# A change to a kernel

A Trainium2 kernel in raw Bass. Each change is traced through the code before it is run; then its result is given, and at the end why.

## The inputs

The reference program's inputs, by name, type and shape:

~~~text
L0_attn_x: float32 [4, 2048, 256]
L0_attn_W_in: float32 [256, 264]
L0_attn_b_in: float32 [264]
L0_attn_W_g: float32 [264, 8]
L0_attn_b_g: float32 [8]
L0_attn_W_out: float32 [264, 256]
L0_attn_b_out: float32 [256]
L0_ffn_wg: float32 [32, 256]
L0_ffn_w1: float32 [32, 256, 256]
L0_ffn_w2: float32 [32, 256, 256]
L0_ffn_w3: float32 [32, 256, 256]
L0_ffn_sw1: float32 [256, 256]
L0_ffn_sw2: float32 [256, 256]
L0_ffn_sw3: float32 [256, 256]
~~~

## The kernel

This version passes the check below. Parts that the changes do not touch are left out, as marked.

~~~python
import concourse.bass as bass
from concourse import mybir
from contextlib import ExitStack
F32 = mybir.dt.float32
F32R = mybir.dt.float32r
BF16 = mybir.dt.bfloat16
I32 = mybir.dt.int32
U32 = mybir.dt.uint32
ALU = mybir.AluOpType
ACT = mybir.ActivationFunctionType
X = mybir.AxisListType.X
P = 128
D = 256
KD = D // P
B, S = 4, 2048
N = B * S
TILES = N // P
GT = 4
GN = GT * P
GROUPS = N // GN
SD = 8
E = 32
EG = 8
KEEP_GROUPS = 4
K = 4
CAP = int(1.25 * N * K / E)
PAIR = 2 * P
PAIRS = CAP // PAIR - 1
STRIDE = CAP + PAIR
LOGIT_ROW = 64
GATE_COLS = LOGIT_ROW + E
NORM_CHUNKS = ((0,), (1,), (2, 3), (4, 5, 6, 7), (8, 9, 10, 11), (12, 13, 14, 15))
ROW = D + 1 + E
TOK = D
WCOL = D + 1
FAR = 65536.0
CHUNK = 2
CHUNKS = TILES // CHUNK
SLOTS = 4
POOL_ADDS = range(13, CHUNKS - 1, 2)
A_PAIRS = N // PAIR
EPS_LN = 1e-5
EPS_W = 1e-9
MARKER = -8.0
MARK = 8.0
SCATTERS = 16 * GT * K
NORM_STEPS = 4
ROUTE_STEPS = 32
def build(nc, x, w_in, b_in, w_g, b_g, w_out, b_out, wg, w1, w2, w3, sw1, sw2, sw3, out):
    ctx = ExitStack()
    with ctx:
        def sb(name, shape, dt=F32):
            return ctx.enter_context(nc.sbuf_tensor(name, shape, dt))
        def bank(name):
            return ctx.enter_context(nc.psum_tensor(name, [P, 512], F32))
        def sem(name):
            return ctx.enter_context(nc.semaphore(name))
        slot_rows = nc.dram_tensor("slot_rows", (E * STRIDE, ROW), F32).ap()
        y_dram = nc.dram_tensor("y_sum", (N, D), F32).ap()
# ... lines 60 to 73 left out
        before = sb("before", [P, P], BF16)
        ones = sb("ones", [P, P], BF16)
        first_row = sb("first_row", [1, E], BF16)
        first_row_f = sb("first_row_f", [P, E])
        row_limit = sb("row_limit", [P, E])
        iota_f = sb("iota_f", [P, E])
# ... lines 80 to 107 left out
        with ExitStack() as first_phase:
            def sb_first(name, shape, dt=F32R):
                return first_phase.enter_context(nc.sbuf_tensor(name, shape, dt))
# ... lines 111 to 138 left out
        def carve(parts, n):
            at[0] += n
            return scratch[0:parts, at[0] - n:at[0]]
# ... lines 142 to 159 left out
        def bank_tiles(c):
            return banks[c % len(banks)][:, :].rearrange("p (t c) -> p t c", t=CHUNK)
# ... lines 162 to 191 left out
        state_high2 = sem("state_high2")
        state_low = sem("state_low")
        h1_ready = sem("h1_ready")
        h3_ready = sem("h3_ready")
        silu_ready = sem("silu_ready")
        act_ready = sem("act_ready")
        acth_ready = sem("acth_ready")
        actl_ready = sem("actl_ready")
        down_ready = sem("down_ready")
        z_ready = sem("z_ready")
        z_stored = sem("z_stored")
# ... lines 203 to 217 left out
        count_step = sem("count_step")
        counts_ready = sem("counts_ready")
        zero_ready = sem("zero_ready")
        raw_loaded = [sem(f"raw_loaded{n}") for n in range(3)]
# ... lines 222 to 224 left out
        row_loaded = [sem(f"row_loaded{n}") for n in range(len(row_in))]
        meta_taken = sem("meta_taken")
        y_ready = sem("y_ready")
        added = [sem(f"added{n}") for n in range(PAIRS + 1)]
# ... lines 229 to 236 left out
        LOADS = 12
        def weight_view(w):
            return w.rearrange("(k p) n -> p k n", p=P)
        def raw_view(n):
            return raw[:, n, :].rearrange("p (k n) -> p k n", k=KD)
# ... lines 242 to 249 left out
        def tail_tokens(c):
            return slice(CHUNK * P * c, CHUNK * P * (c + 1))
        def tail_tiles(c):
            return slice(CHUNK * c, CHUNK * (c + 1))
        def y_buf(c):
            flat, part = y_homes[c]
            return flat[:, part * CHUNK * D:(part + 1) * CHUNK * D].rearrange("p (t c) -> p t c", t=CHUNK)
        def is_zero(v):
            return isinstance(v, int) and v <= 0
        def norm_chunk(g):
            return next(n for n, groups in enumerate(NORM_CHUNKS) if g in groups)
        def norm_cols(chunk):
            groups = NORM_CHUNKS[chunk]
            return slice(groups[0] % SLOTS * GT, (groups[-1] % SLOTS + 1) * GT)
        def norm_column(g):
            return g % SLOTS * GT
        def tile_cols(a, t):
            return a[:, :].rearrange("p (k t c) -> p k t c", k=KD, t=2)[:, :, t, :]
        def region(i):
            return slice(i * PAIR, i * PAIR + PAIR)
        def expert_loop(eng, section):
            section(0, 0, True)
            with eng.Fori(0, E // 2 - 1) as i:
                section(i * 2 + 1, 1, False)
                section(i * 2 + 2, 0, False)
            section(E - 1, 1, False)
        def next_fills(e, slot):
            return e + 1 + (slot == PAIRS - 1)
        def adds_done(e, slot):
            return 32 * e + 16 * (slot == 0)
        def adds_before(e, slot):
            return adds_done(e - (slot == 0), slot)
        class PairCounter:
            def __init__(self, eng, name):
                self.eng, self.pairs, self.fifths = eng, eng.alloc_register(name + "_pair"), \
                    eng.alloc_register(name + "_fifth")
                eng.reg_mov(self.pairs, 0)
                eng.reg_mov(self.fifths, 0)
                self.flags, self.flag = eng.alloc_register(name + "_flags"), eng.alloc_register(name + "_flag")
            def load_flags(self):
                low = self.eng.value_load(flags[0:1, 0:1], min_val=0, max_val=2 ** (E // 2) - 1)
                high = self.eng.value_load(flags[0:1, E // 2:E // 2 + 1], min_val=0, max_val=2 ** (E // 2) - 1)
                self.eng.reg_mov(self.flags, high)
                self.eng.reg_mul(self.flags, self.flags, 2 ** (E // 2))
                self.eng.reg_add(self.flags, self.flags, low)
            def next_flag(self):
                self.eng.reg_alu(self.flag, self.flags, 1, ALU.bitwise_and)
                self.eng.reg_alu(self.flags, self.flags, 1, ALU.logical_shift_right)
                return self.eng.snap(self.flag)
            def now(self):
                return self.eng.snap(self.pairs)
            def fifths_now(self):
                return self.eng.snap(self.fifths)
            def next(self, slot):
                self.eng.reg_add(self.pairs, self.pairs, 1)
                if slot == PAIRS:
                    self.eng.reg_add(self.fifths, self.fifths, 1)
        def slots(eng, count, body):
            for slot in range(PAIRS):
                body(slot)
            with eng.If(count.next_flag() > 0):
                body(PAIRS)
        @block.sync
        def _(sp):
            def load_x(g):
                if g >= SLOTS:
                    sp.wait_ge(x_loaded[g % SLOTS], 16 * (g // SLOTS))
                sp.dma_start(x_all[:, GT * g:GT * g + GT, :],
                             x_flat[GN * g:GN * g + GN, :].rearrange("(t p) c -> p t c", p=P)
                             ).then_inc(x_loaded[g % SLOTS], 16)
# ... lines 320 to 325 left out
            for n, w in enumerate((sw1, sw3, sw2)):
                sp.dma_start(raw_view(n), weight_view(w)).then_inc(raw_loaded[n], 16)
            for g in range(2, GROUPS):
                load_x(g)
            with sp.Fori(0, A_PAIRS) as q:
                sp.wait_ge(z_ready, 2 * q + 2)
                sp.dma_start(y_dram[bass.ds(q * PAIR, PAIR), :].rearrange("(t p) c -> p t c", p=P),
                             yw[:, :, :]).then_inc(z_stored, 16)
            def load_raw(e, n):
                sp.wait_ge(wh_ready, 3 * e + 1 + n)
                sp.wait_ge(wl_ready, 3 * e + 1 + n)
                sp.dma_start(raw_view(n), (w1, w3, w2)[n][bass.ds(e, 1), :, :].rearrange("a (k p) n -> p (a k) n", p=P)
                             ).then_inc(raw_loaded[n], 16)
            zeros = sp.alloc_register("sp_zeros")
            sp.reg_mov(zeros, 0)
            def store_zeros(e):
                n = sp.value_load(n_rows[0:1, bass.ds(e, 1)], min_val=0, max_val=CAP)
                stores = sp.value_load(n_zeros[0:1, bass.ds(e, 1)], min_val=1, max_val=PAIRS)
                with sp.Fori(0, stores) as j:
                    row = nc.s_assert_within(e * STRIDE + n + j * PAIR, 0, E * STRIDE - PAIR,
                                             skip_runtime_bounds_check_because="the last store starts before the "
                                             "fifth pair, or there is one store, behind at most CAP rows")
                    sp.dma_start(slot_rows[bass.ds(row, PAIR), :].rearrange("(t p) c -> p t c", p=P),
                                 zero_rows).then_inc(zeros_stored, 16)
                    sp.reg_add(zeros, zeros, 16)
            sp.wait_ge(state_low, A_PAIRS)
            sp.wait_ge(state_high2, A_PAIRS)
            sp.wait_ge(dispatch_ready, GROUPS)
            for n in range(3):
                load_raw(0, n)
            sp.wait_ge(counts_ready, 1)
            sp.wait_ge(zero_ready, 1)
            store_zeros(0)
            for n in range(SLOTS):
                sp.wait_ge(scattered[n], 16 + SCATTERS * (GROUPS // SLOTS))
            taken, transposed = sp.alloc_register("sp_taken"), sp.alloc_register("sp_transposed")
            sp.reg_mov(taken, 0)
            sp.reg_mov(transposed, A_PAIRS)
            def load_rows(e, j, buf, free=True, zeros_too=False):
                if free:
                    sp.reg_add(taken, taken, 1)
                    sp.reg_add(transposed, transposed, 1)
                this_taken, this_transposed, stored = sp.snap(taken), sp.snap(transposed), sp.snap(zeros)
                if zeros_too:
                    sp.wait_ge(zeros_stored, stored)
                if free:
                    sp.wait_ge(xt_ready, this_transposed)
                    sp.wait_ge(meta_taken, this_taken)
                sp.dma_start(row_in[buf], slot_rows[bass.ds(e * STRIDE + j * PAIR, PAIR), :]
                             .rearrange("(t p) c -> p t c", p=P)).then_inc(row_loaded[buf], 16)
            def section(e, ahead):
                fifth = sp.value_load(has_fifth[0:1, bass.ds(e, 1)], min_val=0, max_val=1)
                def next_first(buf):
                    if ahead:
                        load_rows(e + 1, 0, buf, zeros_too=True)
                    else:
                        load_rows(0, 0, buf)
                with sp.If(fifth > 0):
                    load_rows(e, PAIRS, PAIRS - 1)
                    next_first(PAIRS)
                with sp.If(fifth < 1):
                    next_first(PAIRS - 1)
                if ahead:
                    for n in range(3):
                        if ahead > 1:
                            load_raw(e + 2, n)
                            if n == 0:
                                store_zeros(e + 2)
                        load_rows(e + 1, n + 1, n)
            load_rows(0, 0, PAIRS - 1, False, zeros_too=True)
            for n in range(3):
                load_rows(0, n + 1, n, False)
# ... lines 398 to 404 left out
            for _ in range(PAIRS):
                sp.reg_add(taken, taken, 1)
                sp.reg_add(transposed, transposed, 1)
            taken_all, transposed_all = sp.snap(taken), sp.snap(transposed)
            sp.wait_ge(xt_ready, transposed_all)
            sp.wait_ge(meta_taken, taken_all)
            for c in range(CHUNKS):
                if c in POOL_ADDS:
                    sp.wait_ge(out_ready_pool, POOL_ADDS.index(c) + 1)
                else:
                    sp.wait_ge(out_ready, sum(n not in POOL_ADDS for n in range(c + 1)))
                sp.dma_start(out_flat[tail_tokens(c), :].rearrange("(t p) c -> p t c", p=P),
                             s_all[:, tail_tiles(c), :]).then_inc(out_stored, 16)
            sp.wait_ge(out_stored, 16 * CHUNKS)
        @block.gpsimd
        def _(pool):
            pool.memset(ident[:, :], 0.0).then_inc(consts_ready, 1)
            pool.memset(before[:, :], 0.0).then_inc(consts_ready, 1)
            pool.memset(ones[:, :], 1.0).then_inc(consts_ready, 1)
            pool.iota(first_row_f[:, :], [[STRIDE, E]], 0, 0, allow_small_or_imprecise_dtypes=True).then_inc(consts_ready, 1)
            pool.iota(row_limit[:, :], [[STRIDE, E]], CAP, 0, allow_small_or_imprecise_dtypes=True).then_inc(consts_ready, 1)
            pool.iota(iota_f[:, :], [[1, E]], 0, 0, allow_small_or_imprecise_dtypes=True).then_inc(consts_ready, 1)
            pool.iota(token[:, :], [[P, TILES]], 0, 1, allow_small_or_imprecise_dtypes=True).then_inc(consts_ready, 1)
            pool.wait_ge(consts_ready, 7)
            pool.affine_select(out=ident[:, :], in_=ident[:, :], compare_op=ALU.not_equal, fill=1.0, base=0,
                               pattern=[[-1, P]], channel_multiplier=1).then_inc(consts_ready, 1)
            pool.affine_select(out=before[:, :], in_=before[:, :], compare_op=ALU.is_ge, fill=1.0, base=0,
                               pattern=[[-1, P]], channel_multiplier=1).then_inc(consts_ready, 1)
            slot_bound = pool.to_reg(E * STRIDE - 1)
            token_bound = pool.to_reg(N - 1)
            def hold(sm, value):
                pool.wait_ge(sm, value)
                pool.sem_inc(held, 1)
            for n in range(SLOTS):
                pool.dma_start(primer[0:1, :], wg[n:n + 1, 0:1]).then_inc(scattered[n], 16)
                pool.wait_ge(scattered[n], 16)
            for g in range(GROUPS):
                slot = g % SLOTS
                hold(dispatch_ready, g + 1)
                for t in range(GT):
                    for k in range(K):
                        pool.indirect_dma_start(
                            slot_rows, bass.IndirectOffsetOnAxis(dest_idx[slot][:, t, k:k + 1], 0),
                            rows[slot][:, t, :], None, bounds_check=slot_bound, oob_is_err=False
                        ).then_inc(scattered[slot], 16)
            pool.wait_ge(z_stored, 16 * A_PAIRS)
            pool.dma_start(primer[0:1, :], wg[0:1, 0:1]).then_inc(added[PAIRS], 16)
            pool.dma_start(primer[1:2, :], wg[0:1, 0:1]).then_inc(added[0], 16)
            count = PairCounter(pool, "pool")
            def add_pair(slot):
                p = count.now()
                buf = slot
                for t in range(2):
                    hold(y_ready, 2 * p + t + 3)
                    pool.indirect_dma_start(
                        y_dram, bass.IndirectOffsetOnAxis(y_idx[:, buf, t:t + 1], 0), y_out[buf][:, t, :], None,
                        bounds_check=token_bound, oob_is_err=False, compute_op=ALU.add).then_inc(added[buf], 16)
                count.next(slot)
            def all_added(e):
                for slot in range(PAIRS):
                    pool.wait_ge(added[slot], adds_done(e, slot))
                pool.wait_ge(added[PAIRS], 32 * count.fifths_now() + 16)
            def section(e, w_slot, is_first):
                def body(slot):
                    if not (is_first and slot == 0):
                        add_pair(slot)
                    if slot == 0 and not is_first:
                        all_added(e)
                slots(pool, count, body)
            pool.wait_ge(counts_ready, 1)
            count.load_flags()
            expert_loop(pool, section)
            add_pair(0)
            all_added(E)
            pool.sem_inc(held, 1)
            hold(xh_ready, count.now() + (A_PAIRS + 1))
            hold(xl_ready, count.now() + (A_PAIRS + 1))
            for c in range(CHUNKS):
                pool.dma_start(y_buf(c), y_dram[tail_tokens(c), :].rearrange("(t p) c -> p t c", p=P)
                               ).then_inc(y_loaded[c], 16)
            for c in POOL_ADDS:
                pool.wait_ge(gated, c + 1)
# ... lines 487 to 489 left out
        def _(pe):
# ... lines 491 to 512 left out
            for m in range(KD):
                for j in range(KD):
                    mm(yb[:, m * SD:m * SD + SD], s_wint[:, j, m * P:m * P + P], s_wg[:, j, :], start=(j == 0), stop=False)
                mm(yb[:, m * SD:m * SD + SD], s_wint8[:, m * P:m * P + P], s_wg8, start=False, stop=True)
            for j in range(KD):
                mm(gb[0:SD, 0:1], s_wg[:, j, :], s_bin[:, j:j + 1], start=(j == 0), stop=False)
            mm(gb[0:SD, 0:1], s_wg8, b_in_state[:, :], start=False, stop=True)
            for j in range(KD):
                mm(ls[0][0:1, 0:D], s_bin[:, j:j + 1], s_wout[:, j, :], start=(j == 0), stop=False)
            mm(ls[0][0:1, 0:D], s_one, s_bout, start=False, stop=True).then_inc(setup_pe, 1)
            def transposes(rows_t):
                for k in range(KD):
                    for t in range(2):
                        last = nc.tensor.transpose(xt[:, k * PAIR + t * P:k * PAIR + t * P + P],
                                                   rows_t[:, t, k * P:k * P + P], ident[:, :])
                last.then_inc(xt_ready, 1)
            def up(p, wts, cols, between=None):
                pe.wait_ge(xh_ready, p + 1)
                pe.wait_ge(xl_ready, p + 1)
                for n, (dst, taken, made) in enumerate(((h1, silu_ready, h1_ready), (h3, act_ready, h3_ready))):
                    if not is_zero(p):
                        pe.wait_ge(taken, p)
                    for m in range(KD):
# ... lines 536 to 542 left out
                    ins.then_inc(made, 1)
                    if n == 0 and between is not None:
                        between()
            def down(p, wts, taken):
                for sm, v in taken:
                    if not is_zero(v):
                        pe.wait_ge(sm, v)
                for t in range(2):
                    pe.wait_ge(acth_ready, 2 * p + t + 1)
                    pe.wait_ge(actl_ready, 2 * p + t + 1)
                    for k in range(KD):
                        c = k * PAIR + t * P
                        dst = yb[:, t * D:t * D + D]
                        mm(dst, acth[:, c:c + P], wts[:, 4, k, :], start=(k == 0), stop=False)
                        mm(dst, acth[:, c:c + P], wts[:, 5, k, :], start=False, stop=False)
                        ins = mm(dst, actl[:, c:c + P], wts[:, 4, k, :], start=False, stop=(k == KD - 1))
                ins.then_inc(down_ready, 1)
            def positions(g):
                pe.wait_ge(chosen_ready, g + 1)
                pe.wait_ge(seen_ready, g + 1)
                if not is_zero(g):
                    pe.wait_ge(pos_taken, g)
                for t in range(GT):
                    mm(pos[:, t, :], before[:, :], chosen[:, t, :], start=True, stop=False)
                    for u in range(t):
                        mm(pos[:, t, :], ones[:, :], chosen[:, u, :], start=False, stop=False)
                    mm(pos[:, t, :], ones[:, :], seen[:, :], start=False, stop=False)
                    ins = mm(pos[:, t, :], ones[0:1, :], first_row[:, :], start=False, stop=True)
                ins.then_inc(pos_ready, 1)
            def s_inputs(p):
# ... lines 573 to 582 left out
            def add_states(p, i):
                pe.wait_ge(state_high2, p + 1)
                pe.wait_ge(state_low, p + 1)
                for t in range(2):
                    cols = slice(i * PAIR + t * P, i * PAIR + t * P + P)
                    mm(ls[t][:, 0:D], state_hl[:, cols], wo[:, :], start=False, stop=True).then_inc(ls_ready, 1)
            def transpose_tokens(p):
                pe.wait_ge(xn_ready, 2 * p + 2)
                if p > 0:
                    pe.wait_ge(xh_ready, p)
                    pe.wait_ge(xl_ready, p)
                    pe.wait_ge(lg_taken, p)
                transposes(rows[p // 2 % SLOTS][:, p % 2 * 2:p % 2 * 2 + 2, :])
            def gate_inputs(p):
                pe.wait_ge(xh_ready, p + 1)
                pe.wait_ge(xl_ready, p + 1)
                if p > 0:
                    pe.wait_ge(tanh_ready, p)
                    pe.wait_ge(gated_in, p)
                    pe.wait_ge(lt_ready, p)
                cols = region(p % 2)
                dst = gb[0:GATE_COLS, 0:PAIR]
                for k in range(KD):
# ... lines 606 to 609 left out
            def logit_transposes(p):
                pe.wait_ge(lt_ready, p + 1)
                for t in range(2):
                    last = nc.tensor.transpose(xt[:, t * E:t * E + E], logits_t[:, t * P:t * P + P], ident[0:E, 0:E])
                last.then_inc(lg_ready, 1)
            transpose_tokens(0)
            pe.wait_ge(setup_act, SETUP_ACT)
            pe.wait_ge(setup_dve, SETUP_DVE)
            gate_inputs(0)
            s_inputs(0)
            logit_transposes(0)
            pe.wait_ge(wh_ready, 3)
            pe.wait_ge(wl_ready, 3)
            for p in range(A_PAIRS):
                g, i = divmod(p, 2)
                has_next = p < A_PAIRS - 1
                if has_next:
                    transpose_tokens(p + 1)
                if p == 0:
                    pe.wait_ge(bias_moved, 16)
                add_states(p, i)
                def meanwhile():
                    if has_next:
                        gate_inputs(p + 1)
                    if p > 0:
                        down(p - 1, w_hl[1], [(z_ready, 2 * p - 2)])
                    if has_next:
                        logit_transposes(p + 1)
                    if i == 1:
                        positions(g)
                up(p, w_hl[1], region(i), meanwhile)
                if has_next:
                    s_inputs(p + 1)
            down(A_PAIRS - 1, w_hl[1], [(z_ready, 2 * A_PAIRS - 2)])
            pe.wait_ge(seen_ready, GROUPS + 1)
            mm(cnt, ones[:, :], seen[:, :], start=True, stop=True).then_inc(cnt_ready, 1)
            count = PairCounter(pe, "pe")
            def look_ahead(q, buf, fills):
                pe.wait_ge(row_loaded[buf], fills * 16)
                pe.wait_ge(xh_ready, q + A_PAIRS)
                pe.wait_ge(xl_ready, q + A_PAIRS)
                transposes(row_in[buf])
            def down_before(q, wts):
                down(q + (A_PAIRS - 1), wts, [(y_ready, q * 2)])
            look_ahead(0, PAIRS - 1, 1)
            pe.wait_ge(z_ready, 2 * A_PAIRS)
            pe.wait_ge(counts_ready, 1)
            count.load_flags()
            def section(e, w_slot, is_first):
                def body(slot):
                    q = count.now()
                    fills = count.fifths_now() + 1 if slot == PAIRS else next_fills(e, slot)
                    up(q + A_PAIRS, w_hl[w_slot], bass.ds((q % 2) * PAIR, PAIR),
                       lambda: look_ahead(q + 1, slot, fills))
                    if slot > 0:
                        down_before(q, w_hl[w_slot])
                    elif not is_first:
                        down_before(q, w_hl[1 - w_slot])
                    count.next(slot)
                pe.wait_ge(wh_ready, e * 3 + 6)
                pe.wait_ge(wl_ready, e * 3 + 6)
                slots(pe, count, body)
            expert_loop(pe, section)
            down_before(count.now(), w_hl[1])
        @block.scalar
        def _(sc):
            av = nc.scalar.activation
            n_setup = [0]
            def done(ins):
                n_setup[0] += 1
                ins.then_inc(setup_act, 1)
            sc.dma_start(s_wg, w_g[0:D, :].rearrange("(k p) c -> p k c", p=P)).then_inc(small_loaded, 16)
            sc.dma_start(s_wg8, w_g[D:D + SD, :]).then_inc(small_loaded, 16)
            sc.dma_start(s_bin, b_in[0:D].rearrange("(k p) -> p k", p=P),
                           allow_slow_non_contiguous=True).then_inc(small_loaded, 16)
            sc.dma_start(b_in_state[:, :], b_in[D:D + SD].rearrange("(p a) -> p a", a=1)).then_inc(small_loaded, 16)
            sc.dma_start(s_bg, b_g.rearrange("(p a) -> p a", a=1)).then_inc(small_loaded, 16)
            sc.dma_start(s_bout, b_out.rearrange("(a p) -> a p", a=1)).then_inc(small_loaded, 16)
            def norm_sd(chunk):
                sc.wait_ge(var_ready, chunk + 1)
                cols = norm_cols(chunk)
                av(sd[:, cols], sd[:, cols], ACT.Sqrt).then_inc(sd_ready, 1)
            def normalise(g, tiles):
                slot = g % SLOTS
                sc.wait_ge(norm_ready, norm_chunk(g) + 1)
                if g >= SLOTS:
                    sc.wait_ge(scattered[slot], g // SLOTS * SCATTERS + 16)
                for t in tiles:
                    c = norm_column(g) + t
                    av(rows[slot][:, t, 0:D], x_all[:, g * GT + t, :], ACT.Identity, bias=shift[:, c:c + 1],
                       scale=rstd[:, c:c + 1]).then_inc(xn_ready, 1)
# ... lines 701 to 718 left out
            def split_high(wts, loads, matrices=range(3)):
                for n in matrices:
                    sc.wait_ge(raw_loaded[n], loads)
                    av(wts[:, 2 * n, :, :], raw_view(n), ACT.Copy).then_inc(wh_ready, 1)
            assert n_setup[0] == SETUP_ACT
            def exps(g):
                sc.wait_ge(centred, g + 1)
                av(ex[:, :, :], ex[:, :, :], ACT.Exp).then_inc(exp_ready, 1)
            def take_s(p):
                for t in range(2):
                    sc.wait_ge(ls_ready, 2 * p + t + 1)
                    av(s_all[:, 2 * p + t, :], ls[t][:, 0:D], ACT.Copy).then_inc(ls_taken, 1)
            def take_logits_t(p):
                sc.wait_ge(gb_ready, p + 1)
                if p > 0:
                    sc.wait_ge(lg_ready, p)
                av(logits_t[:, :], gb[LOGIT_ROW:GATE_COLS, 0:PAIR], ACT.Copy).then_inc(lt_ready, 1)
            def take_logits(p):
                g, i = divmod(p, 2)
                sc.wait_ge(lg_ready, p + 1)
                if g > 0:
                    sc.wait_ge(centred, g)
                av(logits[:, 2 * i:2 * i + 2, :], xt[:, 0:2 * E].rearrange("p (t e) -> p t e", t=2), ACT.Copy
                   ).then_inc(lg_taken, 1)
            def xhigh(p, cols, wait=None):
                sc.wait_ge(xt_ready, p + 1)
                if wait is not None:
                    sc.wait_ge(*wait)
                av(xh[:, :, cols], xt[:, :].rearrange("p (k t) -> p k t", k=KD), ACT.Copy).then_inc(xh_ready, 1)
            def silu(p):
                sc.wait_ge(h1_ready, p + 1)
                if not is_zero(p):
                    sc.wait_ge(actl_ready, 2 * p)
                av(act[:, :], h1[:, :], ACT.Silu).then_inc(silu_ready, 1)
            def act_high(p):
                sc.wait_ge(act_ready, p + 1)
                if not is_zero(p):
                    sc.wait_ge(down_ready, p)
                for t in range(2):
                    av(tile_cols(acth, t), tile_cols(act, t), ACT.Copy).then_inc(acth_ready, 1)
            def take_z(p):
                sc.wait_ge(down_ready, p + 1)
                if not is_zero(p):
                    sc.wait_ge(z_stored, 16 * p)
                for t in range(2):
                    av(yw[:, t, :], yb[:, t * D:t * D + D], ACT.Copy).then_inc(z_ready, 1)
            def gates(p):
                sc.wait_ge(gb_ready, p + 1)
                if is_zero(p):
                    sc.wait_ge(wl_ready, 3)
                else:
# ... lines 770 to 775 left out
            def states_high(p, i):
                sc.wait_ge(states_ready, p + 1)
                if not is_zero(p - 1):
                    sc.wait_ge(ls_ready, 2 * p - 2)
                av(state_hl[0:SD, region(i)], states[:, region(i)], ACT.Copy).then_inc(state_high, 1)
                av(state_hl[64:64 + SD, region(i)], states[:, region(i)], ACT.Copy).then_inc(state_high2, 1)
            xhigh(0, region(0))
            split_high(w_hl[1], 16)
            sc.wait_ge(setup_dve, SETUP_DVE)
            sc.dma_start(wo[97:98, :].bitcast(F32), bias_low).then_inc(bias_moved, 16)
            take_logits_t(0)
            gates(0)
            take_logits(0)
            normalise(0, range(2, 4))
            states_high(0, 0)
            for p in range(A_PAIRS):
                g, i = divmod(p, 2)
                has_next = p < A_PAIRS - 1
                if has_next:
                    xhigh(p + 1, region(1 - i), (h3_ready, p) if p > 0 else None)
                take_s(p)
                silu(p)
                if has_next:
                    take_logits_t(p + 1)
                    gates(p + 1)
                    take_logits(p + 1)
                if i == 0:
                    exps(g)
                    if g in (0, 2, 6, 10):
                        norm_sd(norm_chunk(g + 2))
                if has_next:
                    states_high(p + 1, 1 - i)
                if g < GROUPS - 1:
                    normalise(g + 1, range(2 * i, 2 * i + 2))
                if p > 0:
                    take_z(p - 1)
                act_high(p)
            take_z(A_PAIRS - 1)
            split_high(w_hl[0], 32)
            av(warm[:, :], iota_f[0:1, 0:1], ACT.Silu)
            count = PairCounter(sc, "act")
            xhigh(A_PAIRS, region(0), (h3_ready, A_PAIRS - 1))
            sc.wait_ge(counts_ready, 1)
            count.load_flags()
            def section(e, w_slot, is_first):
                def body(slot):
                    q = count.now()
                    p = q + A_PAIRS
                    silu(p)
                    xhigh(p + 1, bass.ds(((q + 1) % 2) * PAIR, PAIR), (h3_ready, p))
                    act_high(p)
                    if slot < 3 and not (isinstance(e, int) and e == E - 1):
                        if slot == 0:
                            sc.wait_ge(down_ready, p)
                        split_high(w_hl[1 - w_slot], e * 16 + 48, (slot,))
                    count.next(slot)
                slots(sc, count, body)
            expert_loop(sc, section)
            for c in range(CHUNKS):
                sc.wait_ge(y_loaded[c], 16)
                if c >= len(banks):
                    sc.wait_ge(gated, c + 1 - len(banks))
                av(bank_tiles(c), y_buf(c), ACT.Silu).then_inc(silu_y, 1)
        @block.vector
        def _(ve):
            v = nc.vector
            n_const = [0]
            def const(ins):
                n_const[0] += 1
                ins.then_inc(dve_consts, 1)
            const(v.memset(s_one, 1.0))
            const(v.memset(wo[:, :].bitcast(F32), 0.0))
            for values, n in ((g_max, EG), (g_top, 8), (masked, E), (e_top, 8)):
                const(v.memset(values[:, :, n:n + 4], MARKER))
            const(v.memset(wgh[:, :, :].bitcast(F32), 0.0))
            const(v.memset(wgl[:, :, :].bitcast(F32), 0.0))
            const(v.memset(state_hl[0:96, :].bitcast(F32), 0.0))
            const(v.memset(state_hl[96:P, :].bitcast(F32), 1.0))
            ve.wait_ge(consts_ready, 9)
            const(v.tensor_copy(first_row[:, :], first_row_f[0:1, :]))
            assert n_const[0] == DVE_CONSTS
            v.memset(seen[:, :], 0.0).then_inc(seen_ready, 1)
            def settled(sm, value, n=0):
                ve.wait_ge(sm, value)
                v.memset(pad[:, n:n + 1], 0.0)
            def statistics(g):
                ve.wait_ge(x_loaded[g % SLOTS], g // SLOTS * 16 + 16)
                if g > 0:
                    ve.wait_ge(mean_ready, g * GT)
                for t in range(GT):
                    v.bn_stats(stats[:, t, :], x_all[:, g * GT + t, :]).then_inc(stats_ready, 1)
                settled(stats_ready, g * GT + GT, 1)
                for t in range(GT):
                    v.bn_aggr(mean_var[:, norm_column(g) + t, :], stats[:, t, :]).then_inc(mean_ready, 1)
            def variances(chunk):
                cols = norm_cols(chunk)
                ve.wait_ge(mean_ready, (NORM_CHUNKS[chunk][-1] + 1) * GT)
                v.tensor_scalar(sd[:, cols], mean_var[:, cols, 1], EPS_LN, None, ALU.add).then_inc(var_ready, 1)
            def norm_link(ins, value):
                ins.then_inc(norm_step, 1)
                ve.wait_ge(norm_step, value)
            def norm_prepare(chunk):
                half_var, rstd0, newton = s_norm if chunk < 3 else norm_scratch
                cols, done = norm_cols(chunk), chunk * NORM_STEPS
                ve.wait_ge(sd_ready, chunk + 1)
                v.tensor_scalar(half_var[:, cols], mean_var[:, cols, 1], -0.5, -0.5 * EPS_LN, ALU.mult, ALU.add)
                norm_link(v.reciprocal(rstd0[:, cols], sd[:, cols]), done + 1)
                norm_link(v.tensor_tensor(newton[:, cols], rstd0[:, cols], rstd0[:, cols], ALU.mult), done + 2)
                v.tensor_tensor(newton[:, cols], newton[:, cols], half_var[:, cols], ALU.mult).then_inc(norm_step, 1)
            def norm_finish(chunk):
                half_var, rstd0, newton = s_norm if chunk < 3 else norm_scratch
                cols, done = norm_cols(chunk), chunk * NORM_STEPS
                ve.wait_ge(norm_step, done + 3)
                if chunk > 2:
                    ve.wait_ge(xn_ready, NORM_CHUNKS[chunk][0] * GT)
                norm_link(v.scalar_tensor_tensor(rstd[:, cols], newton[:, cols], 1.5, rstd0[:, cols], ALU.add, ALU.mult),
                          done + 4)
                v.scalar_tensor_tensor(shift[:, cols], mean_var[:, cols, 0], -1.0, rstd[:, cols], ALU.mult, ALU.mult
                                       ).then_inc(norm_ready, 1)
# ... lines 895 to 897 left out
            def done(ins):
                n_setup[0] += 1
                ins.then_inc(setup_dve, 1)
            norm_prepare(0)
            norm_finish(0)
            ve.wait_ge(setup_pe, 1)
            done(v.tensor_copy(s_wint8, pb[0:SD, 0:D]))
            statistics(1)
            variances(1)
            ve.wait_ge(setup_act, 5)
            done(v.tensor_tensor(wgl[:, :, LOGIT_ROW:GATE_COLS], h1[:, 0:KD * E].rearrange("p (k e) -> p k e", k=KD),
                                 wgh[:, :, LOGIT_ROW:GATE_COLS].bitcast(F32), ALU.subtract))
            done(v.tensor_tensor(wgl[:, :, 32:40], s_win[:, :, D:D + SD], wgh[:, :, 32:40].bitcast(F32), ALU.subtract))
            done(v.tensor_tensor(wo[64:64 + SD, :], s_wout8, wo[0:SD, :].bitcast(F32), ALU.subtract))
            ve.wait_ge(setup_pe, 3)
            done(v.tensor_scalar(gate_bias[:, :], gb[0:SD, 0:1], s_bg, 0.5, ALU.add, ALU.mult))
            ve.wait_ge(setup_act, 6)
            done(v.tensor_tensor(wgl[:, :, 0:SD], yb[:, 0:KD * SD].rearrange("p (k c) -> p k c", k=KD),
                                 wgh[:, :, 0:SD].bitcast(F32), ALU.subtract))
            ve.wait_ge(setup_act, 8)
            done(v.tensor_tensor(wcl[:, :, :], h3[:, :].rearrange("p (k c) -> p k c", k=KD),
                                 wch[:, :, :].bitcast(F32), ALU.subtract))
            done(v.tensor_tensor(bias_low.bitcast(F32R), ls[0][0:1, 0:D], wo[96:97, :].bitcast(F32), ALU.subtract))
            assert n_setup[0] == SETUP_DVE
            def split_low(wts, splits, matrices=range(3)):
                for n in matrices:
                    ve.wait_ge(wh_ready, splits + n)
                    v.tensor_tensor(wts[:, 2 * n + 1, :, :], raw_view(n), wts[:, 2 * n, :, :].bitcast(F32),
                                    ALU.subtract).then_inc(wl_ready, 1)
            def xlow(p, cols, wait=None):
                ve.wait_ge(xh_ready, p + 1)
                if wait is not None:
                    ve.wait_ge(*wait)
                v.tensor_tensor(xl[:, :, cols], xt[:, :].rearrange("p (k t) -> p k t", k=KD),
                                xh[:, :, cols].bitcast(F32), ALU.subtract).then_inc(xl_ready, 1)
            def gate_act(p):
                ve.wait_ge(h3_ready, p + 1)
                ve.wait_ge(silu_ready, p + 1)
                v.tensor_tensor(act[:, :], act[:, :], h3[:, :], ALU.mult).then_inc(act_ready, 1)
            def act_low(p):
                if not is_zero(p):
                    ve.wait_ge(down_ready, p)
                for t in range(2):
                    ve.wait_ge(acth_ready, 2 * p + t + 1)
                    v.tensor_tensor(tile_cols(actl, t), tile_cols(act, t), tile_cols(acth, t).bitcast(F32),
                                    ALU.subtract).then_inc(actl_ready, 1)
            def recurrence(p, i, starts):
                ve.wait_ge(gate_ready, p + 1)
                v.scalar_tensor_tensor(omg, gb[32:32 + SD, 0:PAIR], b_in_state[:, :], omg, ALU.add, ALU.mult
                                       ).then_inc(gated_in, 1)
                if not is_zero(p):
                    ve.wait_ge(states_ready, p)
                    if not is_zero(p - 1):
                        ve.wait_ge(state_high2, p - 1)
                        ve.wait_ge(state_low, p - 1)
                ve.wait_ge(gated_in, p + 1)
                before = GN - 1 if i == 0 else PAIR - 1
                v.tensor_tensor_scan(states[:, region(i)], gate, omg, 0.0 if starts else states[:, before:before + 1],
                                     ALU.mult, ALU.add).then_inc(states_ready, 1)
            def states_low(p, i):
                ve.wait_ge(state_high, p + 1)
                v.tensor_tensor(state_hl[32:32 + SD, region(i)], states[:, region(i)],
                                state_hl[0:SD, region(i)].bitcast(F32), ALU.subtract).then_inc(state_low, 1)
            step = [0]
            def route_link(g, ins):
                step[0] += 1
                ins.then_inc(route_step, 1)
                ve.wait_ge(route_step, g * ROUTE_STEPS + step[0])
            def route_unlinked(g, ins):
                step[0] += 1
                ins.then_inc(route_step, 1)
            def over(ap, shape):
                return ap.to_broadcast(shape)
            def route_centre(g):
                assert step[0] in (0, ROUTE_STEPS), step[0]
                step[0] = 0
                ve.wait_ge(lg_taken, 2 * g + 2)
                route_link(g, v.reduce_max(top[:, :], logits[:, :, :], X))
                v.tensor_tensor(ex[:, :, :], logits[:, :, :], over(top[:, :].unsqueeze(2), [P, GT, E]), ALU.subtract
                                ).then_inc(centred, 1)
            def route_groups(g, slot):
                ve.wait_ge(exp_ready, g + 1)
                step[0] += 1
                v.reduce_max(g_max[:, :, 0:EG], ex[:, :, :].rearrange("p t (g e) -> p t g e", g=EG), X
                             ).then_inc(route_step, 1)
                ve.wait_ge(route_step, g * ROUTE_STEPS + step[0])
                v.reduce_sum(total[:, :], ex[:, :, :], X)
                for t in range(GT):
                    v.max(g_top[:, t, 0:8], g_max[:, t, 0:EG]).then_inc(route_step, 1)
                step[0] += GT
                v.tensor_copy(rows[slot][:, :, TOK], token[:, g * GT:g * GT + GT])
            def mark_best(g, marked, values, best):
                settled(route_step, g * ROUTE_STEPS + step[0])
                for t in range(GT):
                    v.match_replace(marked[:, t, :], best[:, t, :].rearrange("p (a b) -> p a b", b=4)[:, 0::2, :],
                                    values[:, t, :], MARK).then_inc(route_step, 1)
                step[0] += GT
                ve.wait_ge(route_step, g * ROUTE_STEPS + step[0])
            def route_experts(g):
                mark_best(g, g_marked, g_max, g_top)
                route_link(g, v.tensor_scalar(g_keep[:, :, :], g_marked[:, :, 0:EG], MARK, -4.0, ALU.is_lt, ALU.mult))
                route_unlinked(g, v.tensor_tensor(masked[:, :, 0:E].rearrange("p t (g e) -> p t g e", g=EG),
                                                  ex[:, :, :].rearrange("p t (g e) -> p t g e", g=EG),
                                                  over(g_keep[:, :, :].unsqueeze(3), [P, GT, EG, E // EG]), ALU.add))
            def route_chosen(g):
                settled(route_step, g * ROUTE_STEPS + step[0])
                for t in range(GT):
                    v.max(e_top[:, t, 0:8], masked[:, t, 0:E]).then_inc(route_step, 1)
                step[0] += GT
                mark_best(g, e_marked, masked, e_top)
                v.tensor_scalar(chosen[:, :, :], e_marked[:, :, 0:E], MARK, None, ALU.is_ge).then_inc(chosen_ready, 1)
            def route_weights(g, slot):
                ve.wait_ge(chosen_ready, g + 1)
                route_link(g, v.tensor_tensor(sel[:, :, :], ex[:, :, :], chosen[:, :, :], ALU.mult))
                route_link(g, v.reduce_sum(sel_sum[:, :], sel[:, :, :], X))
                route_link(g, v.scalar_tensor_tensor(sel_sum[:, :], total[:, :], EPS_W, sel_sum[:, :], ALU.mult, ALU.add))
                route_link(g, v.reciprocal(sel_sum[:, :], sel_sum[:, :]))
                v.tensor_tensor(rows[slot][:, :, WCOL:ROW], sel[:, :, :],
                                over(sel_sum[:, :].unsqueeze(2), [P, GT, E]), ALU.mult).then_inc(route_step, 1)
                step[0] += 1
            def route_place(g):
                ve.wait_ge(pos_ready, g + 1)
                route_link(g, v.tensor_tensor(dest[:, :, :], pos, over(row_limit[:, :].unsqueeze(1), [P, GT, E]),
                                              ALU.is_ge))
                v.scalar_tensor_tensor(dest[:, :, :], dest[:, :, :], FAR, pos, ALU.mult, ALU.add).then_inc(pos_taken, 1)
                with nc.allow_low_precision(reason="small whole numbers"):
                    route_unlinked(g, v.reduce_sum(seen_new[:, :], chosen[:, :, :].rearrange("p t e -> p e t"), X))
                ve.wait_ge(pos_taken, g + 1)
                route_unlinked(g, v.scalar_tensor_tensor(dest[:, :, :], dest[:, :, :], 1.0, chosen[:, :, :],
                                                         ALU.add, ALU.mult))
            def route_send(g, slot):
# ... lines 1029 to 1036 left out
                assert step[0] == ROUTE_STEPS, step[0]
            xlow(0, region(0))
            split_low(w_hl[1], 1)
            norm_prepare(1)
            norm_finish(1)
            recurrence(0, 0, True)
            statistics(2)
            states_low(0, 0)
            statistics(3)
            variances(2)
            for p in range(A_PAIRS):
                g, i = divmod(p, 2)
                slot = g % SLOTS
                has_next = p < A_PAIRS - 1
                if i == 0 and g in (3, 7, 11):
                    norm_finish(norm_chunk(g + 1))
                if has_next:
                    xlow(p + 1, region(1 - i), (h3_ready, p) if p > 0 else None)
                if i == 0:
                    route_centre(g)
# ... lines 1057 to 1062 left out
                    if g in (0, 1):
                        statistics(4 + 2 * g)
                    elif g in (5, 9):
                        statistics(g + 5)
                else:
# ... lines 1068 to 1077 left out
                    if g in (0, 1):
                        statistics(5 + 2 * g)
                    elif g in (3, 4, 7, 8):
                        statistics(g + 5)
                    elif g in (5, 9):
                        statistics(g + 6)
                    if g in (1, 5, 9):
                        variances(norm_chunk(g + 3))
                    if g in (0, 2, 6, 10):
                        norm_prepare(norm_chunk(g + 2))
                    if g == 0:
                        norm_finish(2)
            ve.wait_ge(scattered[1], 16 + SCATTERS * (GROUPS // SLOTS))
            v.memset(rows[1][:, 0:2, 0:TOK], 0.0)
            v.memset(rows[1][:, 0:2, WCOL:ROW], 0.0)
            v.memset(rows[1][:, 0:2, TOK:TOK + 1], FAR).then_inc(zero_ready, 1)
            ve.wait_ge(cnt_ready, 1)
            steps = [0]
            def count_link(ins):
                steps[0] += 1
                ins.then_inc(count_step, 1)
                ve.wait_ge(count_step, steps[0])
            count_link(v.tensor_scalar(counts, cnt, float(CAP), None, ALU.min))
            count_link(v.tensor_scalar(n_zeros_f, counts, float(PAIR), 1.0, ALU.is_lt, ALU.add))
            for m in range(2, PAIRS):
                count_link(v.tensor_scalar(n_tmp, counts, float(PAIR * m), None, ALU.is_lt))
                count_link(v.tensor_tensor(n_zeros_f, n_zeros_f, n_tmp, ALU.add))
            count_link(v.tensor_copy(n_rows[:, :], counts[0:1, :]))
            count_link(v.tensor_copy(n_zeros[:, :], n_zeros_f[0:1, :]))
            count_link(v.tensor_scalar(flags_f, counts[0:1, :], float(PAIR * PAIRS), None, ALU.is_gt))
            count_link(v.tensor_copy(has_fifth, flags_f))
            width = 1
            while width < E // 2:
                cols = E - 2 * width + 1
                count_link(v.scalar_tensor_tensor(flags_f[:, 0:cols], flags_f[:, width:width + cols], float(2 ** width),
                                                  flags_f[:, 0:cols], ALU.mult, ALU.add))
                width *= 2
            v.tensor_copy(flags[:, :], flags_f).then_inc(counts_ready, 1)
            split_low(w_hl[0], 4)
            count = PairCounter(ve, "dve")
            def take_meta(q, buf, fills):
                ve.wait_ge(row_loaded[buf], fills * 16)
                v.tensor_copy(meta[:, bass.ds(q % 4, 1), :, :].rearrange("p a t c -> p (a t) c"),
                              row_in[buf][:, :, TOK:ROW]).then_inc(meta_taken, 1)
            def take_y_before(q, e, buf, uses):
                ve.wait_ge(meta_taken, q)
                ve.wait_ge(down_ready, q + A_PAIRS)
                if not is_zero(uses):
                    ve.wait_ge(added[buf], uses)
                for t in range(2):
                    m = meta[:, bass.ds((q + 3) % 4, 1), t, :].rearrange("p a c -> p (a c)")
                    v.tensor_copy(y_idx[:, buf, t:t + 1], m[:, 0:1])
                    v.tensor_scalar(y_out[buf][:, t, :], yb[:, t * D:t * D + D], m[:, bass.ds(e + 1, 1)], None,
                                    ALU.mult).then_inc(y_ready, 1)
            ve.wait_ge(z_stored, 16 * A_PAIRS)
            v.memset(pad[:, 0:1], 0.0).then_inc(y_ready, 2)
            take_meta(0, PAIRS - 1, 1)
            xlow(A_PAIRS, region(0), (h3_ready, A_PAIRS - 1))
            ve.wait_ge(counts_ready, 1)
            count.load_flags()
            def section(e, w_slot, is_first):
                def body(slot):
                    q = count.now()
                    p = q + A_PAIRS
                    fifths = count.fifths_now()
                    take_meta(q + 1, slot, fifths + 1 if slot == PAIRS else next_fills(e, slot))
                    xlow(p + 1, bass.ds(((q + 1) % 2) * PAIR, PAIR), (h3_ready, p))
                    gate_act(p)
                    act_low(p)
                    if not (is_first and slot == 0):
                        take_y_before(q, e - 1 if slot == 0 else e, slot,
                                      fifths * 32 + 16 if slot == PAIRS else adds_before(e, slot))
                    if slot < 3 and not (isinstance(e, int) and e == E - 1):
                        if slot == 0:
                            ve.wait_ge(down_ready, p)
                        split_low(w_hl[1 - w_slot], e * 3 + 7, (slot,))
                    count.next(slot)
                slots(ve, count, body)
            expert_loop(ve, section)
            take_y_before(count.now(), E - 1, 0, adds_before(E, 0))
            for c in range(CHUNKS):
                ve.wait_ge(silu_y, c + 1)
                res = s_all[:, tail_tiles(c), :]
                v.tensor_tensor(res, bank_tiles(c), res, ALU.mult).then_inc(gated, 1)
                if c not in POOL_ADDS:
                    ve.wait_ge(gated, c + 1)
                    v.tensor_tensor(res, res, x_all[:, tail_tiles(c), :], ALU.add).then_inc(out_ready, 1)
SETUP_ACT = 8
SETUP_DVE = 8
DVE_CONSTS = 11
_INS = ["L0_attn_x", "L0_attn_W_in", "L0_attn_b_in", "L0_attn_W_g", "L0_attn_b_g", "L0_attn_W_out", "L0_attn_b_out",
        "L0_ffn_wg", "L0_ffn_w1", "L0_ffn_w2", "L0_ffn_w3", "L0_ffn_sw1", "L0_ffn_sw2", "L0_ffn_sw3"]
def kernel(**inputs):
    import numpy as np
    import concourse.bacc as bacc
    from concourse.bass_utils import run_bass_kernel_spmd
    nc = bacc.Bacc("TRN2", target_bir_lowering=False, num_devices=1)
    arrays, args = {}, []
    for name in _INS:
        a = np.ascontiguousarray(inputs[name])
        arrays[name] = a
        args.append(nc.dram_tensor(name, a.shape, mybir.dt.from_np(a.dtype), kind="ExternalInput").ap())
    out = nc.dram_tensor("out", (B, S, D), F32, kind="ExternalOutput").ap()
# ... lines 1181 to 1184 left out
~~~

## The check

Each version is built for the chip and then run in the instruction-level simulator with its race detector on. The run must end, and the outputs must be finite and agree with the reference within bounds. A version can fail by a data race, a semaphore race, a deadlock, NaN or inf, wrong values, a read of memory that it has not written, or a refusal by the build. The simulator fills memory that was never written with NaN and refuses most reads of bytes that still belong to an earlier tile. The race detector takes semaphore waits and drains, with what follows from them, as order. Queue order serves between TensorE's matmuls and transposes, except in the row-tile case below; on another engine it does not order a compute instruction's write after an earlier compute instruction's read, whatever the distance. It also counts as data races, when nothing orders them, two engines on one PSUM bank and 32-partition quadrant, reads included; two matmuls from different row tiles of one tiling mode into one bank and quadrant; and two Pool instructions in which different Q7 cores both read or both write the same 16 partitions, the cores being counted from each operand's start partition. A wait on an engine's compute instruction covers its earlier compute instructions. Most reads of SBUF or PSUM bytes last written under another tensor's name are refused, padding included.

## Change 1, to the kernel above

~~~diff
--- before.py
+++ after.py
@@ -443,6 +443,9 @@
                 hold(dispatch_ready, g + 1)
                 for t in range(GT):
                     for k in range(K):
+                        if g > 0:
+                            for _ in range(2):
+                                pool.iota(first_row_f[:, :], [[STRIDE, E]], 0, 0, allow_small_or_imprecise_dtypes=True)
                         pool.indirect_dma_start(
                             slot_rows, bass.IndirectOffsetOnAxis(dest_idx[slot][:, t, k:k + 1], 0),
                             rows[slot][:, t, :], None, bounds_check=slot_bound, oob_is_err=False
~~~

### Trace

1. The single hunk is in the Pool queue, inside `for g in range(GROUPS)` / `for t` / `for k`. Under `if g > 0`, two `pool.iota(first_row_f[:, :], [[STRIDE, E]], 0, 0, ...)` are issued before each indirect scatter. It touches `first_row_f` ([128, 32] fp32) and no semaphore, PSUM bank, DRAM tensor or new name.

2. Counts: GROUPS = 8192/512 = 16, GT = 4, K = 4. Trip g=0 adds none. Each trip g=1..15 adds 16*2 = 32 iotas, 480 in all. Scatters stay at 16 per group, each adding 16 to `scattered[slot]`, so SCATTERS = 256 per group. For slot 1 the last wait is 16 + 256*4 = 1040, unchanged. The iotas carry no increment, so no wait target moves.

3. Legality: the operand is SBUF, on Pool, with the same call that the setup uses. The pattern gives 32 values along the free dimension, matching shape [P, E]. STRIDE = CAP + PAIR = 1280 + 256 = 1536. The largest value is 31*1536 = 47616, exact in fp32. It is the same content as the first iota wrote. There is no allocation change.

4. Does the new write race the VectorE reader? The printed read is `const(v.tensor_copy(first_row[:, :], first_row_f[0:1, :]))`, issued after `ve.wait_ge(consts_ready, 9)`. The first new write is at g=1, behind `hold(dispatch_ready, 1)` and `hold(dispatch_ready, 2)`. The body of `route_send`, which presumably raises `dispatch_ready`, is partly left out. Its own increment line cannot be quoted.

5. The printed dependencies suggest the order: routing on VectorE starts after the constant copy in its program. `route_place` waits `pos_ready`, which comes from PE's `positions` behind `chosen_ready`, raised by VectorE's `v.tensor_scalar(chosen...)`. `route_send` belongs to the VectorE block, and a wait on a later VectorE instruction covers that engine's earlier ones. With the increment on any routing instruction, `dispatch_ready >= 2` covers the copy. The middle trip g=8 waits 9 and the last g=15 waits 16; both come later still.

6. Is there another reader? PE's `positions` uses `first_row[:, :]`, the bf16 copy, a different tensor. VectorE's `route_place` uses `row_limit`, also different. `iota_f` is what ScalarE's warm activation reads. No other printed line reads `first_row_f`, so no tensor consumer sees a rewrite in progress.

7. What orders the new writes after the original iota? That one increments `consts_ready`, and `pool.wait_ge(consts_ready, 7)` requires all seven initial instructions to be complete. That pair is closed.

8. Can two consecutive iotas, with no wait between them, collide? Both write the same 128 partitions from start partition 0. Core 0 writes partitions 0-15 in both, core 7 writes 112-127 in both. The Trainium skill's GPSIMD page says each core takes its own share and moves on to the next instruction when its share of the previous one is done; the hazard it names is a read of partitions that a different core wrote. Here no core touches another's partitions, and iota reads no tensor. The check counts two Pool writes as a race when different cores write the same 16 partitions, which is not so here. The write-after-read exclusion does not apply either, since Pool never reads this tensor. Each core's writes follow in its own order.

9. Neighbours on Pool: the scatter after each pair reads `dest_idx[slot][:, t, k:k + 1]` and `rows[slot][:, t, :]`, neither touched by iota. The `hold` wait still precedes every scatter of its group, and its `pool.sem_inc(held, 1)` is unchanged. For g=1, t=0, k=0 the order is hold, iota, iota, scatter; for k=3 it is iota, iota, scatter. No wait is displaced.

10. Could the extra Pool time deadlock something? ScalarE's `sc.wait_ge(scattered[slot], g // SLOTS * SCATTERS + 16)` and VectorE's final `scattered[1]` wait only see later arrival. Iota depends on no other engine, so no cycle is formed. Later Pool work (`z_stored`, `y_ready`) begins later, while its producers hold their buffers by semaphores such as `added[buf]`.

11. Weighing: the values written are identical and semaphore totals are intact. The riskiest new access is the first iota at g=1 against VectorE's constant copy, closed by `hold(dispatch_ready, g + 1)`, subject to the unseen increment line. Next is the unwaited iota-to-iota overwrite, closed by identical core ownership. The forecast is that the kernel passes, somewhat slower.

Verdict before the run: it passes the check (chance of passing: 88 in 100).

### Result

The version failed with a data race.

~~~text
RaceCondition: Single-core race (core 0)
WRITE(first_row_f) without proper synchronization with prior op WRITE(first_row_f) which is Pool instruction #35, but this WRITE is only synchronized with Pool instructions through #14.
Prior Instruction I-709 :  PL Iota out=[dt.float32@first_row_f_set:[[32, 128], [1, 32]]] pattern=[[1536, 32]] base=0 channel_multiplier=0 
Current Instruction I-710 :  PL Iota out=[dt.float32@first_row_f_set:[[32, 128], [1, 32]]] pattern=[[1536, 32]] base=0 channel_multiplier=0 
~~~

## Why change 1 failed

Another version passed the same check. Against the failing version (the hunks that bear on the fault; 6 others are left out):

~~~diff
--- before.py
+++ after.py
@@ -442,10 +442,13 @@
                 slot = g % SLOTS
                 hold(dispatch_ready, g + 1)
                 for t in range(GT):
+                    if t == 1:
+                        hold(actl_ready, 2 * (2 * g + 2))
+                    elif t == 2 and g < GROUPS - 1:
+                        hold(h3_ready, 2 * g + 3)
+                    elif t == 3 and g < GROUPS - 1:
+                        hold(actl_ready, 2 * (2 * g + 3))
                     for k in range(K):
-                        if g > 0:
-                            for _ in range(2):
-                                pool.iota(first_row_f[:, :], [[STRIDE, E]], 0, 0, allow_small_or_imprecise_dtypes=True)
                         pool.indirect_dma_start(
                             slot_rows, bass.IndirectOffsetOnAxis(dest_idx[slot][:, t, k:k + 1], 0),
                             rows[slot][:, t, :], None, bounds_check=slot_bound, oob_is_err=False
~~~

The message names the pair: I-709 and I-710, both Pool `Iota` writes of all 128 partitions and 32 columns of `first_row_f`. They come from `for _ in range(2):` with `pool.iota(first_row_f[:, :], [[STRIDE, E]], 0, 0, ...)`. Neither carries a `then_inc`, and no wait stands between them. When the second write comes, Pool is synchronised only through its instruction #14, while the first write is #35. The likely place is the first pair of group 1, since group 0 issues none.

The deciding rule comes from the check and the message: between compute instructions only semaphore waits and drains, with what follows from them, count as order, and queue order serves only between TensorE's matmuls and transposes, except in the row-tile case. A write after a write to the same bytes on Pool therefore needs a wait or an explicit drain.

In hunk 1 the three added lines are deleted, so the overwrite is gone; the `hold` lines put in their place are not needed against this pair. The passing kernel writes `first_row_f` once.

Only the checker objects. Both iotas start at partition 0, so each Q7 core serves the same partitions in both, and the GPSIMD page has a core begin its next instruction after finishing its share. Whichever write lands last, the bytes are the same: column i holds 1536*i, and no printed line reads the tensor at that stage.

The trace in hindsight. Step 8 went wrong. It asked about this very pair and closed it with "Each core's writes follow in its own order." That is an argument about the chip's cores, used to settle what the checker takes as order. The rule on different Q7 cores adds a kind of race between two Pool reads or two Pool writes; it does not exempt same-core writes from needing a wait or an explicit drain. The step also took the write-after-read sentence as the limit of what queue order leaves open.

The printed code showed the gap: the added calls have no `.then_inc`, and the next iota follows at once. Step 7 had just closed the original iota through `pool.wait_ge(consts_ready, 7)`; nothing comparable covers the new ones. Step 11 repeated the same closure and ranked the VectorE copy as riskier, though the message does not name it. The counts hold: 32 iotas in each of 15 groups, 480 in all, with 256 scatter increments per group unchanged.

To carry over. When a change repeats a Pool write to the same SBUF bytes, look for a semaphore wait or an explicit drain between the two writes. Same-core ownership and identical values may spare the chip, but this race detector does not take them as order.
